# A change to a kernel

A Trainium2 kernel in raw Bass. Each change is traced through the code before it is run; then its result is given, and at the end why.

## The inputs

From the reference program:

~~~python
kernel_name = 'mk_dlrm_tower_d1_rec_r8_a25f33'
~~~

The reference program's inputs, by name, type and shape:

~~~text
dense_ctx: float32 [512, 16]
ids: int32 [512, 32]
tbl_0: float32 [125000, 64]
tbl_1: float32 [125000, 64]
tbl_2: float32 [125000, 64]
tbl_3: float32 [1250, 64]
tbl_4: float32 [1000, 64]
tbl_5: float32 [12500, 64]
tbl_6: float32 [12500, 64]
tbl_7: float32 [12500, 64]
tbl_8: float32 [1250, 64]
tbl_9: float32 [1250, 64]
tbl_10: float32 [1000, 64]
tbl_11: float32 [1250, 64]
tbl_12: float32 [1250, 64]
tbl_13: float32 [1000, 64]
tbl_14: float32 [1250, 64]
tbl_15: float32 [1250, 64]
tbl_16: float32 [1000, 64]
tbl_17: float32 [1250, 64]
tbl_18: float32 [1250, 64]
tbl_19: float32 [1000, 64]
tbl_20: float32 [1250, 64]
tbl_21: float32 [1250, 64]
tbl_22: float32 [1250, 64]
tbl_23: float32 [1250, 64]
tbl_24: float32 [1250, 64]
tbl_25: float32 [12500, 64]
tbl_26: float32 [1250, 64]
tbl_27: float32 [12500, 64]
tbl_28: float32 [12500, 64]
tbl_29: float32 [1250, 64]
tbl_30: float32 [12500, 64]
tbl_31: float32 [1250, 64]
W_top1: float32 [272, 512]
b_top1: float32 [512]
W_top2: float32 [512, 256]
b_top2: float32 [256]
W_top3: float32 [256, 1]
L0_rec_W0: float32 [128, 1024]
L0_rec_b0: float32 [128]
L0_rec_W1: float32 [128, 4096]
L0_rec_b1: float32 [128]
~~~

## The kernel

This version passes the check below.

~~~python
import concourse.bass as bass
from concourse import mybir
from contextlib import ExitStack
import numpy as np
B = 512
M = 32
D = 64
O = 128
HALF = M // 2
SHIFTS = 4
LAST = 4
QUART = HALF // 2
GRAM = QUART
OUTER, INNER, SQUARE, NEXT = 0, 16, 24, 32
NEAR = QUART * (QUART + 1) // 2
FAR = HALF
PAIRS = NEAR + 2 * FAR
COLS = PAIRS + GRAM + 1
VCOLS = NEAR + 1 + FAR
WIDE_Z = HALF + QUART
NEAR_X, FAR_X = QUART * WIDE_Z, QUART * HALF
UNIT = 32
SUB = UNIT // 2
GROUP = 8
UNITS = 4
CHUNK = UNIT * UNITS
CHUNKS = B // CHUNK
ALL = CHUNKS * UNITS
PER_GATHER = 128 // M
TILES = UNIT // PER_GATHER
NARROW = 2
BLOCKS = [(u, 2) for u in range(0, ALL - 2, 2)] + [(ALL - 2, 1), (ALL - 1, 1)]
TOP1, TOP2 = 512, 256
DENSE = 16
BANK = 512
W1_PARTS = (0, 2, 8, 16, 24, 32)
def build(nc, table, ids, base, w1t, w0p, w0x, w0g, cin_b, top1, top1d, top2, top3, b_top, dense, out):
    F32, I32 = mybir.dt.float32, mybir.dt.int32
    ALU, ACT = mybir.AluOpType, mybir.ActivationFunctionType
    with ExitStack() as ctx:
        def sb(name, cols, dt=F32):
            return ctx.enter_context(nc.sbuf_tensor(name, [128, cols], dt))
        def sem(name):
            return ctx.enter_context(nc.semaphore(name))
        def at(t, col, dims, part=0, parts=128):
            row = t[:, :].ap[0][0]
            return bass.AP(t[:, :].tensor, part * row + col, [[row, parts]] + dims)
        t_sb = sb("t_sb", 2 * COLS * CHUNK)
        coef = sb("coef", M * (NEAR_X + FAR_X))
        coef_t_at = COLS * CHUNK
        rows = sb("rows", UNITS * TILES * D)
        prod = [sb(f"prod{n}", SUB // 2 * 4 * COLS) for n in range(4)]
        xx = [sb(f"xx{n}", SUB * M) for n in range(2)]
        w1_sb = sb("w1_sb", M * O)
        w0g_sb = sb("w0g_sb", GRAM * O)
        ident = sb("ident", 128)
        stack = [sb(f"stack{n}", UNIT * n) for n in (1, 2)]
        acc_sb = [sb(f"acc_sb{n}", 2 * O) for n in range(2)]
        hid1 = [sb(f"hid1_{n}", TOP1) for n in range(2)]
        hid2 = [sb(f"hid2_{n}", TOP2) for n in range(2)]
        y_sb = sb("y_sb", B)
        cin_bias = sb("cin_bias", 4)
        top_bias = sb("top_bias", 6)
        top3_sb = sb("top3_sb", 2)
        idx = sb("idx", ALL * TILES, I32)
        cross = coef
        far_at = M * NEAR_X
        near_in, far_in = 0, 2 * 4 * (NEAR + 1)
        cross_in = far_in + 2 * 2 * 4 * FAR
        base_in = cross_in + 2 * 4 * QUART * WIDE_Z
        ids_in = base_in + idx.shape[1]
        w0p_at = coef_t_at + 128 * VCOLS
        w0x_at = w0p_at + 2 * 4 * VCOLS
        top1_at, top1d_at = 0, 2 * TOP1
        top2_at = top1d_at + TOP1
        dense_at = top2_at + 4 * TOP2
        z_at = dense_at + B
        psum = ctx.enter_context(nc.psum_tensor("psum", [128, 8 * BANK], F32))
        def bank(n, col=0, cols=BANK, part=0, parts=128):
            return psum[part:part + parts, n * BANK + col:n * BANK + col + cols]
        XT = (0, 6)
        ACC = 1
        TG = 2
        TOP = 7
        Z_BANK = [TOP] * 6 + [XT[0]] * 3
        C_BANKS = (TOP, ACC, TG, TG + 1)
        W_BANKS = (TG, TG + 1, TG + 2, TG + 3, ACC, TOP)
        ids_in_sb = sem("ids_in_sb")
        w0p_in_sb, w0x_in_sb = sem("w0p_in_sb"), sem("w0x_in_sb")
        w1_in_sb = [sem(f"w1_in_sb{n}") for n in range(len(W1_PARTS) - 1)]
        small_in_sb = sem("small_in_sb")
        top_in_sb = sem("top_in_sb")
        w0g_in_sb = sem("w0g_in_sb")
        idx_ready = sem("idx_ready")
        ident_zero, ident_ready = sem("ident_zero"), sem("ident_ready")
        gathered = [[sem(f"gathered{s}_{g}") for g in range(2)] for s in range(UNITS)]
        xt_done = sem("xt_done")
        xx_ready = sem("xx_ready")
        gram_ready = sem("gram_ready")
        prod_ready = sem("prod_ready")
        fills_ready = sem("fills_ready")
        w0_ready = sem("w0_ready")
        bias_ready = sem("bias_ready")
        t_done = sem("t_done")
        t_copied = [sem(f"t_copied{p}") for p in range(2)]
        packed = [sem(f"packed{b}") for b in range(len(BLOCKS))]
        block_done = sem("block_done")
        acc_copied = sem("acc_copied")
        z_done, z_copied = sem("z_done"), sem("z_copied")
        stack_ready = sem("stack_ready")
        u_done = sem("u_done")
        u_copied = sem("u_copied")
        fold_step = sem("fold_step")
        coef_tr = sem("coef_tr")
        coef_ready = [sem(f"coef_ready{n}") for n in range(2)]
        l1_done, l1_ready = sem("l1_done"), sem("l1_ready")
        l2_done, l2_ready = sem("l2_done"), sem("l2_ready")
        l3_done, l3_ready = sem("l3_done"), sem("l3_ready")
        stored = sem("stored")
        SLOTS = [(n, 2) for n in range(0, M, 2)]
        STEPS_W = (("near", 0), ("near", 1), ("far", 0), ("far", 1), ("near", 2), ("near", 3))
        for kind, n in STEPS_W:
            SLOTS += [(QUART * n + x, 2) for x in range(0, QUART, 2)] if kind == "near" else [(HALF * n + x, 4) for x in range(0, HALF, 4)]
        FIRST = M // 2
        V_GROUPS = -(-VCOLS // 4)
        COPIER = [n % 2 for n in range(V_GROUPS)]
        FOLD_ALL = 12
        TOP_DMAS = 6
        def wait(eng, s, n):
            if n > 0:
                eng.wait_ge(s, n)
        block = ctx.enter_context(nc.Block())
        def t_at(u):
            return u // UNITS % 2 * COLS * CHUNK + u % UNITS * UNIT
        BOTH, FIRST_GROUP, SECOND_GROUP = (0, 2), (0, 1), (1, 1)
        LAST_HALF = 2 * ALL - 1
        def copier(half, n):
            if half < 2 * NARROW or half == LAST_HALF - 1:
                return [(0, BOTH), (1, BOTH)] if n == 0 else []
            if half == LAST_HALF:
                return [(n, BOTH)]
            return [(1, FIRST_GROUP), (0, BOTH)] if n == 0 else [(1, SECOND_GROUP)]
        def copied(n, groups):
            halves = sum(copier(h, n) != [] for h in range(2 * NARROW, groups // 2))
            return (min(groups, 4 * NARROW) if n == 0 else 0) + halves
        def transpose_rows(pe, u, g):
            pe.wait_ge(gathered[u % UNITS][g], 16 * TILES // 2 * (u // UNITS + 1))
            for ready in (xx_ready, prod_ready):
                wait(pe, ready, 2 * (u - 1) + g + 1)
            for t in range(TILES // 4):
                c = (u % UNITS * TILES + TILES // 2 * g + 2 * t) * D
                last = pe.matmul(bank(XT[g], 128 * t, 128), rows[:, c:c + 2 * D], ident[:, :],
                                 is_transpose=True, start=True, stop=True)
            last.then_inc(xt_done, 1)
        def narrow_group(pe, u, v):
            g = v // 2
            p, x0 = prod[2 * (u % 2) + g], g * SUB // 2 * M
            for n in range(GROUP // 2):
                j = GROUP // 2 * (v % 2) + n
                x = x0 + j * M
                for k in range(2):
                    for e in range(2):
                        y = (4 * j + 2 * k + e) * COLS
                        for r in range(2):
                            last = pe.matmul(bank(TG + 2 * (v % 2) + r, n * COLS, COLS, 32 * (2 * e + k), M),
                                             xx[u % 2][D * r:D * (r + 1), x:x + M],
                                             p[D * r:D * (r + 1), y:y + COLS], start=True, stop=True)
            return last
        def wide_group(pe, u, v):
            g = v // 2
            p, x0 = prod[2 * (u % 2) + g], g * SUB // 2 * M
            for n in range(2):
                for i in range(2):
                    j = 4 * (v % 2) + 2 * i + n
                    x, y = x0 + j * M, 4 * j * COLS
                    for k in range(2):
                        for r in range(2):
                            last = pe.matmul(bank(TG + 2 * (v % 2) + r, 2 * n * COLS, 2 * COLS, 32 * (2 * i + k), M),
                                             xx[u % 2][D * r:D * (r + 1), x:x + M],
                                             p[D * r:D * (r + 1), y + 2 * k * COLS:y + 2 * (k + 1) * COLS],
                                             start=True, stop=True)
            return last
        def t_group(pe, u, v):
            if v % 2 == 0:
                pe.wait_ge(gram_ready, 2 * u + v // 2 + 1)
                pe.wait_ge(prod_ready, 2 * u + v // 2 + 1)
            for n in range(2 if u < NARROW or v % 2 == 0 else 0):
                wait(pe, t_copied[n], copied(n, 4 * u + v - (1 if u < NARROW else 0)))
            last = (narrow_group if u < NARROW else wide_group)(pe, u, v)
            last.then_inc(t_done, 1)
        def t_half(pe, u, g):
            t_group(pe, u, 2 * g)
            t_group(pe, u, 2 * g + 1)
        def narrow_copy(act, u, v):
            act.wait_ge(t_done, 4 * u + v + 1)
            src = at(psum, (TG + 2 * (v % 2)) * BANK, [[1, COLS], [BANK, 2], [COLS, GROUP // 2]])
            dst = at(t_sb, t_at(u) + v * GROUP // 2, [[CHUNK, COLS], [SUB, 2], [1, GROUP // 2]])
            act.activation(dst, src, ACT.Copy).then_inc(t_copied[0], 1)
        def wide_copy(eng, copy, n, u, g):
            mine = copier(2 * u + g, n)
            if not mine:
                return
            if u == UNITS and g == 0:
                eng.wait_ge(coef_tr, V_GROUPS)
            if u >= 2 * UNITS:
                eng.wait_ge(block_done, (u - 2 * UNITS) // 2 + 1)
            for p, (t, groups) in mine:
                eng.wait_ge(t_done, 4 * u + 2 * g + t + groups)
                for e in range(2):
                    src = at(psum, (TG + 2 * t) * BANK + e * COLS, [[1, COLS], [BANK, 2 * groups], [2 * COLS, 2]], D * p, D)
                    dst = at(t_sb, t_at(u) + g * SUB + GROUP * p + 4 * t, [[CHUNK, COLS], [2, 2 * groups], [1, 2]], D * e, D)
                    last = copy(dst, src)
            last.then_inc(t_copied[n], 1)
        def act_copy_t(act, u, g):
            if u < NARROW:
                narrow_copy(act, u, 2 * g)
                narrow_copy(act, u, 2 * g + 1)
            else:
                wide_copy(act, lambda o, i: act.activation(o, i, ACT.Copy), 0, u, g)
        def dve_copy_t(dve, u, g):
            wide_copy(dve, dve.tensor_copy, 1, u, g)
        def act_xx(act, u, g):
            act.wait_ge(xt_done, 2 * u + g + 1)
            wait(act, t_done, 4 * (u - 2) + 2 * (g + 1))
            x0 = g * SUB // 2 * M
            act.activation(xx[u % 2][:, x0:x0 + SUB // 2 * M], bank(XT[g], 0, SUB // 2 * M), ACT.Copy).then_inc(xx_ready, 1)
        def act_gram(act, u, g):
            act.wait_ge(xx_ready, 2 * u + g + 1)
            wait(act, t_done, 4 * (u - 2) + 2 * (g + 1))
            src = at(xx[u % 2], g * SUB // 2 * M, [[GRAM, 2 * SUB], [1, GRAM]])
            dst = at(prod[2 * (u % 2) + g], PAIRS, [[COLS, 2 * SUB], [1, GRAM]])
            act.activation(dst, src, ACT.Copy).then_inc(gram_ready, 1)
        def products(dve, u, g):
            p, x, x0 = prod[2 * (u % 2) + g], xx[u % 2], g * SUB // 2 * M
            dve.wait_ge(xt_done, 2 * u + g + 1)
            dve.wait_ge(xx_ready, 2 * u + g + 1)
            wait(dve, t_done, 4 * (u - 2) + 2 * (g + 1))
            def pairs(col, out, first, a, second, b):
                return dve.tensor_tensor(at(p, col, out), at(psum, XT[g] * BANK + a, first), at(x, x0 + b, second), ALU.mult)
            pairs(OUTER, [[COLS, 2 * SUB], [4, 4], [1, 4]], [[QUART, 2 * SUB], [1, 4], [0, 4]], 0,
                  [[QUART, 2 * SUB], [0, 4], [1, 4]], 4)
            pairs(INNER, [[COLS, 2 * SUB], [4, 2], [2, 2], [1, 2]], [[QUART, 2 * SUB], [4, 2], [1, 2], [0, 2]], 0,
                  [[QUART, 2 * SUB], [4, 2], [0, 2], [1, 2]], 2)
            pairs(SQUARE, [[COLS, 2 * SUB], [1, QUART]], [[QUART, 2 * SUB], [1, QUART]], 0,
                  [[QUART, 2 * SUB], [1, QUART]], 0)
            pairs(NEXT, [[COLS, 2 * SUB], [1, 4]], [[QUART, 2 * SUB], [2, 4]], 0, [[QUART, 2 * SUB], [2, 4]], 1)
            pairs(NEAR, [[COLS, 2 * SUB], [1, 2 * FAR]], [[HALF, SUB], [1, QUART], [0, QUART]], 0,
                  [[HALF, SUB], [0, QUART], [1, QUART]], QUART).then_inc(prod_ready, 1)
        Z_HALF, Z_QUART = (QUART, 0, 0, 0), (0, HALF, HALF, HALF)
        def w_bank(n):
            return W_BANKS[n % len(W_BANKS)]
        def w_bank_free(pe, n):
            wait(pe, u_copied, n - len(W_BANKS) + 1)
        def pair_products(pe, n):
            x0, count = SLOTS[n]
            w_bank_free(pe, n)
            if n == 0:
                pe.wait_ge(w0_ready, 1)
            for x in range(x0, x0 + count):
                if x in W1_PARTS:
                    pe.wait_ge(w1_in_sb[W1_PARTS.index(x)], 16)
                last = pe.matmul(bank(w_bank(n), (x - x0) * 4 * VCOLS, 4 * VCOLS), w1_sb[:, x * O:(x + 1) * O],
                                 at(t_sb, w0p_at + x // HALF * 4 * VCOLS, [[1, 4 * VCOLS]]), start=True, stop=True)
            last.then_inc(u_done, 1)
        def near_products(pe, n):
            x0, count = SLOTS[n]
            w_bank_free(pe, n)
            if n == FIRST:
                pe.wait_ge(w0_ready, 2)
            for x in range(x0, x0 + count):
                last = pe.matmul(bank(w_bank(n), (x - x0) * NEAR_X, NEAR_X), w1_sb[:, x * O:(x + 1) * O],
                                 at(t_sb, w0x_at + x // QUART * NEAR_X, [[1, NEAR_X]]), start=True, stop=True)
            last.then_inc(u_done, 1)
        def far_products(pe, n):
            x0, count = SLOTS[n]
            w_bank_free(pe, n)
            q = x0 // QUART ^ 1
            for x in range(x0, x0 + count):
                last = pe.matmul(bank(w_bank(n), (x - x0) * FAR_X, FAR_X), w1_sb[:, x * O:(x + 1) * O],
                                 at(t_sb, w0x_at + q * NEAR_X + Z_HALF[q], [[WIDE_Z, QUART], [1, HALF]]), start=True, stop=True)
            last.then_inc(u_done, 1)
        def copy_pairs(act, n):
            act.wait_ge(u_done, n + 1)
            src = at(psum, w_bank(n) * BANK, [[4 * VCOLS, 2], [VCOLS, 4], [1, VCOLS]])
            dst = at(t_sb, coef_t_at + SLOTS[n][0], [[1, 2], [M, 4], [128, VCOLS]])
            act.activation(dst, src, ACT.Copy).then_inc(u_copied, 1)
        def copy_cross(act, n):
            x0, count = SLOTS[n]
            c, size = (x0 * NEAR_X, 2 * NEAR_X) if count == 2 else (far_at + x0 * FAR_X, 4 * FAR_X)
            act.wait_ge(u_done, n + 1)
            act.activation(cross[:, c:c + size], bank(w_bank(n), 0, size), ACT.Copy).then_inc(u_copied, 1)
        def add_cross(dve, col, block, field, dims, src, src_dims):
            dst = coef_t_at + col * 128 + M * block + field
            return dve.tensor_tensor(at(t_sb, dst, dims), at(t_sb, dst, dims), at(cross, src, src_dims), ALU.add)
        def near_parts(q):
            k, e = divmod(q, 2)
            if q in (0, 3):
                return [(0, QUART if q == 0 else 0, WIDE_Z)]
            return [(Z_HALF[q], HALF * (1 - k), HALF), (Z_QUART[q], HALF * k + QUART * (1 - e), QUART)]
        def fold_near(dve, q, second):
            YS, XS, block, x = WIDE_Z, NEAR_X, 2 * (q % 2) + q // 2, q * QUART
            for z, f, n in near_parts(q):
                def add(col, dims, x_n, y_n, strides):
                    return add_cross(dve, col, block, f, [[128 * d, c] for d, c in dims] + [[1, n]],
                                     (x + x_n) * XS + y_n * YS + z, [[d, c] for d, (_, c) in zip(strides, dims)] + [[1, n]])
                add(OUTER, [(4, 4), (1, 4)], *((4, 0, (YS, XS)) if second else (0, 4, (XS, YS))))
                for m in (0, 4):
                    add(INNER + m, [(2, 2), (1, 2)], *((m + 2, m, (YS, XS)) if second else (m, m + 2, (XS, YS))))
                last = add(NEXT, [(1, 4)], *((1, 0) if second else (0, 1)), (2 * XS + 2 * YS,))
                if not second:
                    last = add(SQUARE, [(1, QUART)], 0, 0, (XS + YS,))
            last.then_inc(fold_step, 1)
        def fold_far(dve, k, second):
            def add(col, blocks, dims, x, a, src_dims):
                block = [[M * (blocks[1] - blocks[0]), len(blocks)]]
                return add_cross(dve, NEAR + 1 + col, blocks[0], HALF * (1 - k), block + dims + [[1, HALF]],
                                 far_at + (HALF * k + x) * FAR_X + a * HALF, src_dims + [[1, HALF]])
            for half in range(1 if k == 0 else 2):
                blocks, step = ((0, 1, 2, 3), 2) if k == 0 else ((1 - half, 3 - half), 4)
                if second:
                    for n in range(2):
                        last = add(n * QUART, blocks, [[128, QUART]], QUART, 2 * half + n, [[step * HALF, len(blocks)], [FAR_X, QUART]])
                else:
                    last = add(0, blocks, [[128, FAR]], 2 * half, 0, [[step * FAR_X, len(blocks)], [HALF, FAR]])
            last.then_inc(fold_step, 1)
        def copied_w(dve, step):
            dve.wait_ge(u_copied, FIRST + 4 * (step + 1))
        def transpose_coef(pe, n):
            if n == 0:
                pe.wait_ge(fold_step, FOLD_ALL)
            if n >= 4:
                pe.wait_ge(coef_ready[COPIER[n - 4]], COPIER[:n - 3].count(COPIER[n - 4]))
            for i in range(4 * n, min(4 * n + 4, VCOLS)):
                c = coef_t_at + i * 128
                last = pe.matmul(bank(C_BANKS[n % 4], (i - 4 * n) * 128, 128), t_sb[:, c:c + 128],
                                 ident[:, :], is_transpose=True, start=True, stop=True)
            last.then_inc(coef_tr, 1)
        def copy_coef(eng, copy, n):
            c = min(4, VCOLS - 4 * n) * O
            eng.wait_ge(coef_tr, n + 1)
            copy(coef[:, 4 * n * O:4 * n * O + c], bank(C_BANKS[n % 4], 0, c)).then_inc(coef_ready[COPIER[n]], 1)
        PARTS = (0, 13, 25, NEAR + 1, VCOLS)
        T_COL = [*range(NEAR), COLS - 1, *range(NEAR, NEAR + FAR)]
        def pack(sp, b):
            u, units = BLOCKS[b]
            for n in range(2):
                wait(sp, t_copied[n], copied(n, 4 * (u + units)))
            for e in range(2):
                for k in range(2):
                    dims = [[CHUNK, FAR], [1, units * UNIT]]
                    c, p = t_at(u) + NEAR * CHUNK, 2 * M * e + HALF * (1 - k)
                    sp.dma_start(at(t_sb, c, dims, p + M * (1 - k), HALF),
                                 at(t_sb, c + FAR * CHUNK, dims, p + M * k, HALF)).then_inc(packed[b], 16)
        def contract(pe, b, part):
            u, units = BLOCKS[b]
            if part == 0:
                for n in range(2):
                    wait(pe, t_copied[n], copied(n, 4 * (u + units)))
                wait(pe, acc_copied, b)
                for i in range(GRAM):
                    contract_tile(pe, b, i, GRAM, 0, PAIRS + i, w0g_sb[:, i * O:(i + 1) * O])
            if part == 3:
                pe.wait_ge(packed[b], 4 * 16)
            for i in range(PARTS[part], PARTS[part + 1]):
                last = contract_tile(pe, b, i, VCOLS, 1, T_COL[i], coef[:, i * O:(i + 1) * O])
            if part == 3:
                last.then_inc(block_done, 1)
        def contract_tile(pe, b, i, n, half, col, w):
            u, units = BLOCKS[b]
            width = units * UNIT
            places = 128 // width
            c, j = t_at(u) + col * CHUNK, i % places * width
            return pe.matmul(bank(ACC, half * O, O, j, width), t_sb[:, c:c + width], w,
                             start=i < places, stop=i >= n - places, tile_position=(0, j))
        def copy_acc(eng, copy, b):
            eng.wait_ge(block_done, b + 1)
            wait(eng, z_done, b - 1)
            copy(acc_sb[b % 2][:, :], bank(ACC, 0, 2 * O)).then_inc(acc_copied, 1)
        def z_out(b, n):
            width = BLOCKS[b][1] * UNIT
            return bank(Z_BANK[b], 2 * O + n * width, width)
        def sum_z(pe, b):
            if b == 0:
                pe.wait_ge(stack_ready, 2)
            pe.wait_ge(acc_copied, b + 1)
            if Z_BANK[b] == TOP:
                wait(pe, l3_ready, b // 2)
            wait(pe, z_copied, b)
            for n in range(2):
                last = pe.matmul(z_out(b, n), acc_sb[b % 2][:, n * O:(n + 1) * O], stack[BLOCKS[b][1] - 1][:, :],
                                 start=True, stop=True)
            last.then_inc(z_done, 1)
        def copy_z(act, b):
            act.wait_ge(z_done, b + 1)
            u, units = BLOCKS[b]
            for n in range(2):
                last = act.activation(at(w1_sb, z_at + n * B + u * UNIT, [[1, units * UNIT]]), z_out(b, n),
                                      ACT.Identity, bias=cin_bias[:, 2 + n:3 + n])
            last.then_inc(z_copied, 1)
        END = CHUNKS - 1
        L1_LAST = [bank(TG + j, 0, CHUNK) for j in range(TOP1 // 128)]
        L2_LAST = [bank(XT[0], 0, CHUNK), bank(ACC, 0, CHUNK)]
        L3_LAST = bank(TG, 0, CHUNK, 0, 1)
        Z_BLOCKS = [sum(u < UNITS * (c + 1) for u, units in BLOCKS) for c in range(CHUNKS)]
        def l1_out(c, j):
            return L1_LAST[j] if c == END else bank(TOP, j * CHUNK, CHUNK)
        def l2_out(c, j):
            return L2_LAST[j] if c == END else bank(TOP, j * CHUNK, CHUNK)
        def l3_out(c):
            return L3_LAST if c == END else bank(TOP, 2 * CHUNK, CHUNK, 0, 1)
        def l1(pe, c):
            if c == 0:
                pe.wait_ge(top_in_sb, TOP_DMAS * 16)
            def dense_part(j):
                pe.matmul(l1_out(c, j), w1_sb[:, top1d_at + 128 * j:top1d_at + 128 * (j + 1)],
                          w1_sb[:, dense_at + c * CHUNK:dense_at + (c + 1) * CHUNK], start=True, stop=False)
            for j in range(TOP1 // 128 if c == END else 0):
                dense_part(j)
            pe.wait_ge(z_copied, Z_BLOCKS[c])
            for j in range(TOP1 // 128):
                if c < END:
                    dense_part(j)
                for n in range(2):
                    w, z = top1_at + n * TOP1 + 128 * j, z_at + n * B + c * CHUNK
                    last = pe.matmul(l1_out(c, j), w1_sb[:, w:w + 128], w1_sb[:, z:z + CHUNK], start=False, stop=(n == 1))
                if c == END or j == TOP1 // 128 - 1:
                    last.then_inc(l1_done, 1)
        def l1_relu(act, c):
            for j in range(TOP1 // 128):
                act.wait_ge(l1_done, c + 1 + (j if c == END else 0))
                act.activation(hid1[c % 2][:, j * CHUNK:(j + 1) * CHUNK], l1_out(c, j), ACT.Relu,
                               bias=top_bias[:, j:j + 1]).then_inc(l1_ready, 1)
        def l2(pe, c):
            for j in range(TOP2 // 128):
                for n in range(TOP1 // 128):
                    if j == 0 and (c == END or n == 0):
                        pe.wait_ge(l1_ready, TOP1 // 128 * c + (n + 1 if c == END else TOP1 // 128))
                    w = top2_at + n * TOP2 + 128 * j
                    last = pe.matmul(l2_out(c, j), w1_sb[:, w:w + 128], hid1[c % 2][:, n * CHUNK:(n + 1) * CHUNK],
                                     start=(n == 0), stop=(n == 3))
                if c == END or j == TOP2 // 128 - 1:
                    last.then_inc(l2_done, 1)
        def l2_relu(act, c):
            for j in range(TOP2 // 128):
                act.wait_ge(l2_done, c + 1 + (j if c == END else 0))
                act.activation(hid2[c % 2][:, j * CHUNK:(j + 1) * CHUNK], l2_out(c, j), ACT.Relu,
                               bias=top_bias[:, 4 + j:5 + j]).then_inc(l2_ready, 1)
        def l3(pe, c):
            for n in range(TOP2 // 128):
                if c == END or n == 0:
                    pe.wait_ge(l2_ready, TOP2 // 128 * c + (n + 1 if c == END else TOP2 // 128))
                last = pe.matmul(l3_out(c), top3_sb[:, n:n + 1], hid2[c % 2][:, n * CHUNK:(n + 1) * CHUNK],
                                 start=(n == 0), stop=(n == 1))
            last.then_inc(l3_done, 1)
        def copy_y(act, c):
            act.wait_ge(l3_done, c + 1)
            act.activation(y_sb[0:1, c * CHUNK:(c + 1) * CHUNK], l3_out(c), ACT.Copy).then_inc(l3_ready, 1)
        EVEN = 12
        def top_step(u, n):
            c = (u - n) // UNITS
            return c if 0 <= c < END - 1 and u == UNITS * c + n else None
        @block.sync
        def _(sp):
            sp.dma_start(at(t_sb, ids_in, [[1, idx.shape[1]]]).bitcast(I32), ids).then_inc(ids_in_sb, 16)
            sp.dma_start(at(t_sb, near_in, [[1, cross_in - near_in]]), w0p).then_inc(w0p_in_sb, 16)
            for n, (x0, x1) in enumerate(zip(W1_PARTS, W1_PARTS[1:])):
                sp.dma_start(w1_sb[:, x0 * O:x1 * O], w1t[:, x0 * O:x1 * O]).then_inc(w1_in_sb[n], 16)
            sp.dma_start(at(t_sb, cross_in, [[1, base_in - cross_in]]), w0x).then_inc(w0x_in_sb, 16)
            sp.dma_start(cin_bias[:, 0:2], cin_b).then_inc(small_in_sb, 16)
            sp.dma_start(top_bias[:, :], b_top).then_inc(small_in_sb, 16)
            sp.dma_start(w0g_sb[:, :], w0g).then_inc(w0g_in_sb, 16)
            sp.wait_ge(u_done, len(SLOTS))
            sp.dma_start(top3_sb[:, :], top3).then_inc(top_in_sb, 16)
            pack(sp, 0)
            sp.wait_ge(t_done, 4 * 3)
            sp.dma_start(w1_sb[:, top1_at:top1_at + TOP1], top1[:, 0:TOP1]).then_inc(top_in_sb, 16)
            sp.wait_ge(t_done, 4 * 4)
            sp.dma_start(w1_sb[:, top1_at + TOP1:top1_at + 2 * TOP1], top1[:, TOP1:2 * TOP1]).then_inc(top_in_sb, 16)
            pack(sp, 1)
            sp.wait_ge(t_done, 4 * 5)
            sp.dma_start(w1_sb[:, top2_at:top2_at + 4 * TOP2], top2).then_inc(top_in_sb, 16)
            sp.wait_ge(t_done, 4 * 6)
            sp.dma_start(w1_sb[:, top1d_at:top1d_at + TOP1], top1d).then_inc(top_in_sb, 16)
            sp.dma_start(w1_sb[:, dense_at:dense_at + B], dense).then_inc(top_in_sb, 16)
            for b in range(2, len(BLOCKS)):
                pack(sp, b)
            sp.wait_ge(l3_ready, CHUNKS)
            sp.dma_start(out, y_sb[0:1, :]).then_inc(stored, 16)
            sp.wait_ge(stored, 16)
        @block.gpsimd
        def _(pool):
            pool.memset(ident[:, :], 0.0).then_inc(ident_zero, 1)
            pool.wait_ge(ident_zero, 1)
            pool.affine_select(out=ident[:, :], in_=ident[:, :], compare_op=ALU.not_equal, fill=1.0, base=0,
                               pattern=[[-1, 128]], channel_multiplier=1).then_inc(ident_ready, 1)
            pool.wait_ge(idx_ready, 1)
            for u in range(ALL):
                s = u % UNITS
                for n in range(TILES):
                    if u >= UNITS and n % (TILES // 2) == 0:
                        pool.wait_ge(xt_done, 2 * (u - UNITS) + n // (TILES // 2) + 1)
                    c = (s * TILES + n) * D
                    g = u * TILES + n
                    pool.indirect_dma_start(rows[:, c:c + D], None, table[:, :],
                                            bass.IndirectOffsetOnAxis(ap=idx[:, g:g + 1], axis=0))\
                        .then_inc(gathered[s][n // (TILES // 2)], 16)
        @block.tensor
        def _(pe):
            pe.wait_ge(ident_ready, 1)
            for n in range(10):
                pe.matmul(bank(TG, 0, 128), ident[:, :], ident[:, :], start=True, stop=True)
            for n in range(FIRST):
                if n == 9:
                    transpose_rows(pe, 0, 0)
                pair_products(pe, n)
            transpose_rows(pe, 0, 1)
            for step, (kind, _) in enumerate(STEPS_W):
                for n in range(FIRST + 4 * step, FIRST + 4 * (step + 1)):
                    (near_products if kind == "near" else far_products)(pe, n)
                    if n in (FIRST + 6, FIRST + 10):
                        transpose_rows(pe, 1, (FIRST + 6, FIRST + 10).index(n))
                    if n == FIRST + 21:
                        transpose_rows(pe, 2, 0)
            pe.wait_ge(u_copied, len(SLOTS))
            pe.wait_ge(fills_ready, 1)
            for u in range(NARROW):
                t_half(pe, u, 0)
                t_half(pe, u, 1)
            transpose_rows(pe, 2, 1)
            for n in range(V_GROUPS):
                if n == C_BANKS.index(TG):
                    pe.wait_ge(t_copied[0], copied(0, 4 * NARROW - 1))
                transpose_coef(pe, n)
            for n in range(2):
                wait(pe, coef_ready[n], COPIER.count(n))
            pe.wait_ge(w0g_in_sb, 16)
            for u in range(2, EVEN):
                b = u // 2 - 1
                for g in range(2):
                    if b == 0:
                        contract(pe, b, 2 * (u % 2) + g)
                    if u < EVEN - 1:
                        transpose_rows(pe, u + 1, g)
                    t_half(pe, u, g)
                    if u == EVEN - 1:
                        transpose_rows(pe, u + 1, g)
                    if b > 0:
                        contract(pe, b, 2 * (u % 2) + g)
                    if g == 0 and top_step(u, 7) is not None:
                        l1(pe, top_step(u, 7))
                    if g == 1 and top_step(u, 7) is not None:
                        l2(pe, top_step(u, 7))
                    if g == 0 and top_step(u, 8) is not None:
                        l3(pe, top_step(u, 8))
                if u % 2 == 0 and b >= 1:
                    sum_z(pe, b - 1)
            t_half(pe, 12, 0)
            l3(pe, 1)
            contract(pe, 5, 0)
            transpose_rows(pe, 13, 0)
            sum_z(pe, 4)
            t_half(pe, 12, 1)
            contract(pe, 5, 1)
            contract(pe, 5, 2)
            transpose_rows(pe, 13, 1)
            t_half(pe, 13, 0)
            contract(pe, 5, 3)
            transpose_rows(pe, 14, 0)
            sum_z(pe, 5)
            t_half(pe, 13, 1)
            l1(pe, 2)
            transpose_rows(pe, 14, 1)
            t_half(pe, 14, 0)
            contract(pe, 6, 0)
            contract(pe, 6, 1)
            transpose_rows(pe, 15, 0)
            t_half(pe, 14, 1)
            contract(pe, 6, 2)
            transpose_rows(pe, 15, 1)
            contract(pe, 6, 3)
            t_half(pe, 15, 0)
            for part in range(4):
                contract(pe, 7, part)
            t_half(pe, 15, 1)
            sum_z(pe, 6)
            l2(pe, 2)
            contract(pe, 8, 0)
            contract(pe, 8, 1)
            sum_z(pe, 7)
            contract(pe, 8, 2)
            l3(pe, 2)
            contract(pe, 8, 3)
            sum_z(pe, 8)
            l1(pe, 3)
            l2(pe, 3)
            l3(pe, 3)
        @block.scalar
        def _(act):
            def plain(o, i):
                return act.activation(o, i, ACT.Copy)
            act.dma_start(at(t_sb, base_in, [[1, idx.shape[1]]]).bitcast(I32), base).then_inc(ids_in_sb, 16)
            for n in range(FIRST):
                if n == 9:
                    act_xx(act, 0, 0)
                    act_gram(act, 0, 0)
                copy_pairs(act, n)
            act_xx(act, 0, 1)
            act_gram(act, 0, 1)
            for n in range(FIRST, len(SLOTS)):
                if n in (FIRST + 7, FIRST + 11):
                    act_xx(act, 1, (FIRST + 7, FIRST + 11).index(n))
                    act_gram(act, 1, (FIRST + 7, FIRST + 11).index(n))
                copy_cross(act, n)
            def copies(u, g):
                act_copy_t(act, u, g)
            def fields_in(u, g):
                act_xx(act, u, g)
                act_gram(act, u, g)
            for u in range(NARROW):
                copies(u, 0)
                copies(u, 1)
                fields_in(2, u)
            for n in range(V_GROUPS):
                if COPIER[n] == 0:
                    copy_coef(act, plain, n)
            act.wait_ge(bias_ready, 1)
            for u in range(2, EVEN):
                if u % 2 == 0 and u >= 4:
                    copy_acc(act, plain, u // 2 - 2)
                for g in range(2):
                    if u < EVEN - 1:
                        fields_in(u + 1, g)
                        copies(u, g)
                    else:
                        copies(u, g)
                        fields_in(u + 1, g)
                    if g == 0 and top_step(u, 7) is not None:
                        l1_relu(act, top_step(u, 7))
                    if g == 1 and top_step(u, 7) is not None:
                        l2_relu(act, top_step(u, 7))
                    if g == 0 and top_step(u, 8) is not None:
                        copy_y(act, top_step(u, 8))
                if u % 2 == 0 and u >= 4:
                    copy_z(act, u // 2 - 2)
            copy_acc(act, plain, 4)
            copies(12, 0)
            copy_y(act, 1)
            fields_in(13, 0)
            copy_z(act, 4)
            copies(12, 1)
            fields_in(13, 1)
            copies(13, 0)
            copy_acc(act, plain, 5)
            fields_in(14, 0)
            copy_z(act, 5)
            copies(13, 1)
            fields_in(14, 1)
            l1_relu(act, 2)
            copies(14, 0)
            fields_in(15, 0)
            copies(14, 1)
            fields_in(15, 1)
            copy_acc(act, plain, 6)
            copies(15, 0)
            copies(15, 1)
            copy_z(act, 6)
            l2_relu(act, 2)
            copy_z(act, 7)
            copy_y(act, 2)
            copy_z(act, 8)
            l1_relu(act, 3)
            l2_relu(act, 3)
            copy_y(act, 3)
        @block.vector
        def _(dve):
            dve.wait_ge(ids_in_sb, 32)
            n = idx.shape[1]
            dve.tensor_tensor(idx[:, :], at(t_sb, ids_in, [[1, n]]).bitcast(I32),
                              at(t_sb, base_in, [[1, n]]).bitcast(I32), ALU.add).then_inc(idx_ready, 1)
            dve.wait_ge(w0p_in_sb, 16)
            for n, c, w, by in ((NEAR + 1, 0, near_in, 0), (FAR, NEAR + 1, far_in, 4 * FAR)):
                size = 4 * n * (2 if by else 1)
                last = dve.tensor_tensor(at(t_sb, w0p_at + c, [[4 * VCOLS, 2], [VCOLS, 4], [1, n]]),
                                         at(t_sb, w, [[by, 2], [n, 4], [1, n]]),
                                         at(t_sb, w + size, [[by, 2], [n, 4], [1, n]]), ALU.add)
            last.then_inc(w0_ready, 1)
            for n in range(8):
                last = dve.memset(at(prod[n // 2], COLS * (1 + SUB * (n % 2)) - 1, [[COLS, SUB]]), 1.0)
            last.then_inc(fills_ready, 1)
            dve.wait_ge(fills_ready, 1)
            products(dve, 0, 0)
            dve.wait_ge(w0x_in_sb, 16)
            n = 4 * QUART * WIDE_Z
            dve.tensor_tensor(at(t_sb, w0x_at, [[1, n]]), at(t_sb, cross_in, [[1, n]]),
                              at(t_sb, cross_in + n, [[1, n]]), ALU.add).then_inc(w0_ready, 1)
            products(dve, 0, 1)
            dve.wait_ge(ident_ready, 1)
            dve.tensor_tensor(stack[1][:, :], ident[:, 0:2 * UNIT], ident[:, 2 * UNIT:4 * UNIT], ALU.add)\
                .then_inc(stack_ready, 1)
            dve.wait_ge(stack_ready, 1)
            dve.tensor_tensor(stack[0][:, :], stack[1][:, 0:UNIT], stack[1][:, UNIT:2 * UNIT], ALU.add)\
                .then_inc(stack_ready, 1)
            dve.wait_ge(small_in_sb, 32)
            dve.tensor_scalar(cin_bias[:, 2:4], cin_bias[:, 0:2], float(D), None, ALU.mult).then_inc(bias_ready, 1)
            copied_w(dve, 0)
            fold_near(dve, 0, False)
            dve.wait_ge(fold_step, 1)
            fold_near(dve, 0, True)
            copied_w(dve, 1)
            fold_near(dve, 1, False)
            dve.wait_ge(fold_step, 3)
            fold_near(dve, 1, True)
            products(dve, 1, 0)
            products(dve, 1, 1)
            copied_w(dve, 2)
            fold_far(dve, 0, False)
            dve.wait_ge(fold_step, 5)
            fold_far(dve, 0, True)
            copied_w(dve, 3)
            fold_far(dve, 1, False)
            dve.wait_ge(fold_step, 7)
            fold_far(dve, 1, True)
            copied_w(dve, 4)
            fold_near(dve, 2, False)
            dve.wait_ge(fold_step, 9)
            fold_near(dve, 2, True)
            copied_w(dve, 5)
            fold_near(dve, 3, False)
            dve.wait_ge(fold_step, 11)
            fold_near(dve, 3, True)
            for n in range(V_GROUPS):
                if COPIER[n] == 1:
                    copy_coef(dve, dve.tensor_copy, n)
            products(dve, 2, 0)
            products(dve, 2, 1)
            for u in range(2, ALL - 1):
                for g in range(2):
                    dve_copy_t(dve, u, g)
                    products(dve, u + 1, g)
            copy_acc(dve, dve.tensor_copy, 7)
            dve_copy_t(dve, ALL - 1, 0)
            dve_copy_t(dve, ALL - 1, 1)
            copy_acc(dve, dve.tensor_copy, 8)
def _near():
    out = np.zeros((2, 2, NEAR, 2), np.int64)
    for e in range(2):
        for k in range(2):
            at = [(a, 4 + b) for a in range(4) for b in range(4)]
            at += [(4 * n + a, 4 * n + 2 + b) for n in range(2) for a in range(2) for b in range(2)]
            at += [(h, h) for h in range(QUART)] + [(2 * h, 2 * h + 1) for h in range(4)]
            out[e, k] = np.array(at) + HALF * k + QUART * e
    return out.reshape(4, NEAR, 2)
def _far():
    out = np.zeros((2, 2, 2, FAR, 2), np.int64)
    for x_half in range(2):
        k = 1 - x_half
        for e in range(2):
            for half in range(2):
                a = QUART // 2 * e + 2 * half
                out[x_half, e, k ^ half] = [(HALF * k + a + m // QUART, HALF * k + QUART + m % QUART) for m in range(FAR)]
    return out.reshape(2, 4, FAR, 2)
def _cross():
    out = np.zeros((4, QUART, WIDE_Z, 2), np.int64)
    for q in range(4):
        other = [HALF * (1 - q // 2) + n for n in range(HALF)]
        near = [(q ^ 1) * QUART + n for n in range(QUART)]
        for y in range(QUART):
            out[q, y] = [(q * QUART + y, z) for z in (near + other if q == 0 else other + near)]
    return out
def kernel(**inputs):
    import concourse.bacc as bacc
    from concourse import mybir as _mybir
    from concourse.bass_utils import run_bass_kernel_spmd
    a = {name: np.asarray(x) for name, x in inputs.items()}
    tables = [a[f"tbl_{f}"] for f in range(M)]
    starts = np.cumsum([0] + [t.shape[0] for t in tables])[:-1].astype(np.int32)
    ids = np.concatenate([
        a["ids"][:NARROW * UNIT].reshape(NARROW, 2, TILES // 2, PER_GATHER, M).transpose(3, 4, 0, 2, 1).reshape(128, -1),
        a["ids"][NARROW * UNIT:].reshape(-1, 2, 2, 2, 2, 2, M).transpose(2, 5, 6, 0, 1, 3, 4).reshape(128, -1)], axis=1)
    base = np.ascontiguousarray(np.broadcast_to(np.tile(starts, PER_GATHER)[:, None], ids.shape))
    w0 = a["L0_rec_W0"].reshape(O, M, M)
    w1 = a["L0_rec_W1"].reshape(O, M, O)
    def both(at):
        return np.stack([w0[:, at[..., 0], at[..., 1]], w0[:, at[..., 1], at[..., 0]]], axis=1)
    near = _near()
    w0n = np.zeros((O, 2, 4, NEAR + 1), w0.dtype)
    w0n[..., :NEAR] = both(near)
    w0n[:, 1, :, :NEAR][:, near[..., 0] == near[..., 1]] = 0
    w0n[:, 0, 0, NEAR] = a["L0_rec_b0"]
    w0p = np.concatenate([w0n.reshape(O, -1), both(_far()).reshape(O, -1)], axis=1)
    w0x = both(_cross())
    w0g = w0.reshape(O, M, 2, 2, GRAM).transpose(3, 2, 1, 4, 0).reshape(128, GRAM * O)
    arrays = {
        "table": np.concatenate(tables, axis=0),
        "ids": ids,
        "base": base,
        "w1t": w1.transpose(2, 1, 0).reshape(O, M * O),
        "w0p": w0p,
        "w0x": w0x.reshape(O, -1),
        "w0g": w0g,
        "cin_b": np.stack([a["L0_rec_b0"], a["L0_rec_b1"]], axis=1),
        "top1": a["W_top1"][:2 * O].reshape(2, O, TOP1).transpose(1, 0, 2).reshape(O, -1),
        "top1d": np.pad(a["W_top1"][2 * O:], ((0, 128 - DENSE), (0, 0))),
        "top2": a["W_top2"].reshape(4, 128, TOP2).transpose(1, 0, 2).reshape(128, -1),
        "top3": a["W_top3"].reshape(2, 128).T,
        "b_top": np.concatenate([a["b_top1"].reshape(4, 128), a["b_top2"].reshape(2, 128)], axis=0).T,
        "dense": np.pad(a["dense_ctx"].T, ((0, 128 - DENSE), (0, 0))),
    }
    arrays = {name: np.ascontiguousarray(x) for name, x in arrays.items()}
    nc = bacc.Bacc("TRN2", target_bir_lowering=False, num_devices=1)
    args = [nc.dram_tensor(name, x.shape, _mybir.dt.from_np(x.dtype), kind="ExternalInput").ap()
            for name, x in arrays.items()]
    out = nc.dram_tensor("out", (4, B // 4), _mybir.dt.float32, kind="ExternalOutput").ap()
    build(nc, *args, out)
    r = run_bass_kernel_spmd(nc, [arrays], core_ids=[0])
    return r.results[0]["out"].reshape(B, 1)
~~~

## The check

Each version is built for the chip and then run in the instruction-level simulator with its race detector on. The run must end, and the outputs must be finite and agree with the reference within bounds. A version can fail by a data race, a semaphore race, a deadlock, NaN or inf, wrong values, a read of memory that it has not written, or a refusal by the build. The simulator fills memory that was never written with NaN and refuses most reads of bytes that still belong to an earlier tile.

## Change 1, to the kernel above

~~~diff
--- before.py
+++ after.py
@@ -82,7 +82,6 @@
         ACC = 1
         TG = 2
         TOP = 7
-        Z_BANK = [TOP] * 6 + [XT[0]] * 3
         C_BANKS = (TOP, ACC, TG, TG + 1)
         W_BANKS = (TG, TG + 1, TG + 2, TG + 3, ACC, TOP)
         ids_in_sb = sem("ids_in_sb")
@@ -378,13 +377,12 @@
             copy(acc_sb[b % 2][:, :], bank(ACC, 0, 2 * O)).then_inc(acc_copied, 1)
         def z_out(b, n):
             width = BLOCKS[b][1] * UNIT
-            return bank(Z_BANK[b], 2 * O + n * width, width)
+            return bank(TOP, 2 * O + n * width, width)
         def sum_z(pe, b):
             if b == 0:
                 pe.wait_ge(stack_ready, 2)
             pe.wait_ge(acc_copied, b + 1)
-            if Z_BANK[b] == TOP:
-                wait(pe, l3_ready, b // 2)
+            wait(pe, l3_ready, min(b // 2, END))
             wait(pe, z_copied, b)
             for n in range(2):
                 last = pe.matmul(z_out(b, n), acc_sb[b % 2][:, n * O:(n + 1) * O], stack[BLOCKS[b][1] - 1][:, :],
@@ -455,7 +453,7 @@
         def copy_y(act, c):
             act.wait_ge(l3_done, c + 1)
             act.activation(y_sb[0:1, c * CHUNK:(c + 1) * CHUNK], l3_out(c), ACT.Copy).then_inc(l3_ready, 1)
-        EVEN = 12
+        EVEN = 10
         def top_step(u, n):
             c = (u - n) // UNITS
             return c if 0 <= c < END - 1 and u == UNITS * c + n else None
@@ -539,11 +537,8 @@
                 for g in range(2):
                     if b == 0:
                         contract(pe, b, 2 * (u % 2) + g)
-                    if u < EVEN - 1:
-                        transpose_rows(pe, u + 1, g)
+                    transpose_rows(pe, u + 1, g)
                     t_half(pe, u, g)
-                    if u == EVEN - 1:
-                        transpose_rows(pe, u + 1, g)
                     if b > 0:
                         contract(pe, b, 2 * (u % 2) + g)
                     if g == 0 and top_step(u, 7) is not None:
@@ -554,42 +549,56 @@
                         l3(pe, top_step(u, 8))
                 if u % 2 == 0 and b >= 1:
                     sum_z(pe, b - 1)
+            t_half(pe, 10, 0)
+            contract(pe, 4, 0)
+            contract(pe, 4, 1)
+            transpose_rows(pe, 11, 0)
+            t_half(pe, 10, 1)
+            contract(pe, 4, 2)
+            sum_z(pe, 3)
+            contract(pe, 4, 3)
+            l1(pe, 1)
+            transpose_rows(pe, 11, 1)
+            t_half(pe, 11, 0)
+            l2(pe, 1)
+            t_half(pe, 11, 1)
+            l3(pe, 1)
+            transpose_rows(pe, 12, 0)
+            sum_z(pe, 4)
+            contract(pe, 5, 0)
+            contract(pe, 5, 1)
+            transpose_rows(pe, 12, 1)
             t_half(pe, 12, 0)
-            l3(pe, 1)
-            contract(pe, 5, 0)
+            contract(pe, 5, 2)
+            contract(pe, 5, 3)
+            t_half(pe, 12, 1)
             transpose_rows(pe, 13, 0)
-            sum_z(pe, 4)
-            t_half(pe, 12, 1)
-            contract(pe, 5, 1)
-            contract(pe, 5, 2)
+            sum_z(pe, 5)
+            l1(pe, 2)
+            t_half(pe, 13, 0)
             transpose_rows(pe, 13, 1)
-            t_half(pe, 13, 0)
-            contract(pe, 5, 3)
+            l2(pe, 2)
+            t_half(pe, 13, 1)
             transpose_rows(pe, 14, 0)
-            sum_z(pe, 5)
-            t_half(pe, 13, 1)
-            l1(pe, 2)
-            transpose_rows(pe, 14, 1)
-            t_half(pe, 14, 0)
+            l3(pe, 2)
             contract(pe, 6, 0)
             contract(pe, 6, 1)
+            t_half(pe, 14, 0)
+            transpose_rows(pe, 14, 1)
+            contract(pe, 6, 2)
+            contract(pe, 6, 3)
+            t_half(pe, 14, 1)
             transpose_rows(pe, 15, 0)
-            t_half(pe, 14, 1)
-            contract(pe, 6, 2)
+            sum_z(pe, 6)
+            for part in range(3):
+                contract(pe, 7, part)
+            t_half(pe, 15, 0)
             transpose_rows(pe, 15, 1)
-            contract(pe, 6, 3)
-            t_half(pe, 15, 0)
+            contract(pe, 7, 3)
+            t_half(pe, 15, 1)
+            sum_z(pe, 7)
             for part in range(4):
-                contract(pe, 7, part)
-            t_half(pe, 15, 1)
-            sum_z(pe, 6)
-            l2(pe, 2)
-            contract(pe, 8, 0)
-            contract(pe, 8, 1)
-            sum_z(pe, 7)
-            contract(pe, 8, 2)
-            l3(pe, 2)
-            contract(pe, 8, 3)
+                contract(pe, 8, part)
             sum_z(pe, 8)
             l1(pe, 3)
             l2(pe, 3)
@@ -628,12 +637,8 @@
                 if u % 2 == 0 and u >= 4:
                     copy_acc(act, plain, u // 2 - 2)
                 for g in range(2):
-                    if u < EVEN - 1:
-                        fields_in(u + 1, g)
-                        copies(u, g)
-                    else:
-                        copies(u, g)
-                        fields_in(u + 1, g)
+                    fields_in(u + 1, g)
+                    copies(u, g)
                     if g == 0 and top_step(u, 7) is not None:
                         l1_relu(act, top_step(u, 7))
                     if g == 1 and top_step(u, 7) is not None:
@@ -642,31 +647,43 @@
                         copy_y(act, top_step(u, 8))
                 if u % 2 == 0 and u >= 4:
                     copy_z(act, u // 2 - 2)
+            copy_acc(act, plain, 3)
+            copies(10, 0)
+            fields_in(11, 0)
+            copies(10, 1)
+            copy_z(act, 3)
             copy_acc(act, plain, 4)
+            l1_relu(act, 1)
+            fields_in(11, 1)
+            copies(11, 0)
+            l2_relu(act, 1)
+            copies(11, 1)
+            copy_y(act, 1)
+            fields_in(12, 0)
+            copy_z(act, 4)
+            fields_in(12, 1)
             copies(12, 0)
-            copy_y(act, 1)
+            copy_acc(act, plain, 5)
+            copies(12, 1)
             fields_in(13, 0)
-            copy_z(act, 4)
-            copies(12, 1)
+            copy_z(act, 5)
+            l1_relu(act, 2)
+            copies(13, 0)
             fields_in(13, 1)
-            copies(13, 0)
-            copy_acc(act, plain, 5)
+            l2_relu(act, 2)
+            copies(13, 1)
             fields_in(14, 0)
-            copy_z(act, 5)
-            copies(13, 1)
+            copy_y(act, 2)
+            copies(14, 0)
             fields_in(14, 1)
-            l1_relu(act, 2)
-            copies(14, 0)
+            copy_acc(act, plain, 6)
+            copies(14, 1)
             fields_in(15, 0)
-            copies(14, 1)
+            copy_z(act, 6)
+            copies(15, 0)
             fields_in(15, 1)
-            copy_acc(act, plain, 6)
-            copies(15, 0)
             copies(15, 1)
-            copy_z(act, 6)
-            l2_relu(act, 2)
             copy_z(act, 7)
-            copy_y(act, 2)
             copy_z(act, 8)
             l1_relu(act, 3)
             l2_relu(act, 3)
~~~

### Trace

1. Hunks in order.
 - `Z_BANK` is deleted. `z_out` always names `bank(TOP, 2 * O + ...)`, PSUM bank 7.
 - `sum_z` always waits `l3_ready >= min(b // 2, END)`.
 - `EVEN` goes from 12 to 10, so the PE and ACT loops cover u=2..9. The u == EVEN-1 special orders go away in both.
 - The PE tail is rewritten for units 10..15, blocks 4..8 and top chunks 1..3.
 - The ACT tail is rewritten to match. SP, Pool and DVE are unchanged.

2. Names. `Z_BANK` was used only in `z_out` and `sum_z`, and both uses are replaced. `END = CHUNKS - 1` = 3 stands after the `def sum_z`, but is bound before any block body calls it. No unbound name appears.

3. Completeness.
 - The PE loop at u=9 issues `transpose_rows(10, 0/1)`, and the tail starts with `t_half(10,0)`. The tail has transposes 11..15 with both g, each once, and halves 10..15, each once.
 - Contracts: the loop does blocks 0..3 (u=8,9 is b=3), and the tail does 4..8 with four parts each.
 - `sum_z`: the loop does 0,1,2 (u=4,6,8), the tail 3..8.
 - `top_step(u,7)` is non-None only at u=7 and `top_step(u,8)` only at u=8, both c=0. The tail holds chunks 1,2,3 of l1, l2 and l3.
 - ACT: `copy_acc` 0..2 in the loop and 3..6 in the tail, 7 and 8 on DVE. `copy_z` is 0..2 then 3..8. `fields_in` is up to 10 in the loop, then 11..15. `copies` 10..15 are complete, and the relus and `copy_y` 1..3 are there. Semaphore totals are therefore kept.

4. Does bank TOP now collide? Chunk c<3 writes all 512 columns in `l1_out`, and z sits at columns 256..383.
 - `sum_z(4)` waits l3_ready>=2, so `copy_y(1)` has finished. `sum_z(5)` waits the same 2 and z_copied 5.
 - `l1(2)` waits `z_copied >= Z_BLOCKS[2]` = 6 before its first matmul, since for c<END `dense_part` follows the wait.
 - `sum_z(6)`, `(7)` and `(8)` wait l3_ready>=3, that is `copy_y(2)`, which is the last reader of TOP's top-network data. Each also waits `z_copied >= b`, so the ACT read of the previous z is over before the next write.
 - Chunk 3 uses banks 2..5, then 0 and 1, then 2. Inside chunks 1 and 2, `l2` waits the full l1_ready and `l3` the full l2_ready. The bank is ordered throughout.

5. Can `min(b // 2, END)` be unreachable? b=6 needs 3. PE issues `l3(2)` before `contract(6,0)` and `sum_z(6)`. ACT's `copy_y(2)` follows `fields_in(14,0)`, whose `transpose_rows(14,0)` is issued just before `l3(2)`. For b=8, 4 is capped to 3, where 4 would have needed `copy_y(3)`. Reachable.

6. PE and ACT at units 10 and 11.
 - `contract(4,0)` needs acc_copied 4. ACT's `copy_acc(3)` is first in its tail and needs block_done 4 (loop u=9) and z_done 2.
 - `transpose_rows(11,0)` needs xx_ready and prod_ready 21, from unit 10. `t_half(10,1)` needs halves through 20 copied: ACT `copies(10,0)` comes second.
 - `sum_z(3)` needs z_copied 3 and l3_ready 1, both from the loop. `l1(1)` needs z_copied 4: ACT first passes `fields_in(11,0)` (xt_done 23, issued) and `copies(10,1)` (t_done 44, issued), then `copy_z(3)`.
 - `copy_acc(4)` needs block_done 5 from `contract(4,3)`, issued before `l1(1)`. `l1_relu(1)` follows, then `fields_in(11,1)` with xt_done 24, issued after `l1(1)`.
 - `l2(1)` needs l1_ready 8, met. `t_half(11,1)` needs `copies(11,0)`, which ACT runs before `l2_relu(1)`. `l3(1)` needs l2_ready 4. ACT `copies(11,1)` and `copy_y(1)` find their producers already issued. No cycle.

7. DVE, whose order is fixed as copy(11,0), products(12,0), copy(11,1), products(12,1). Could products(12,0) hold back something PE needs before `transpose_rows(12,0)`? `t_half(11,1)` needs prod_ready 24 and copies through half 22 only, both earlier in DVE order. `contract(5,0)` needs half 23, but stands after `transpose_rows(12,0)`, and ACT's `fields_in(12,0)` comes right after `copy_y(1)`. `sum_z(4)` finds acc_copied 5. This closes too.

8. Units 12 and 13.
 - ACT runs `copy_z(4)` (sum_z(4) issued), then `fields_in(12,1)` (xt_done 26, issued before `t_half(12,0)`), then `copies(12,0)` with block_done>=3.
 - `copy_acc(5)` needs block_done 6 from `contract(5,3)`, issued before `t_half(12,1)`, which itself needs only half 24. `fields_in(13,0)`, `copy_z(5)` and `l1_relu(2)` match PE's transpose(13,0), `sum_z(5)` and `l1(2)`.
 - `t_half(13,0)` needs copies of half 25, earlier on ACT. `l2(2)` needs l1_ready 12. `t_half(13,1)` needs gram_ready 28, given by `fields_in(13,1)` before `l2_relu(2)`. `l3(2)` needs l2_ready 6. Consistent.

9. Units 14 and 15.
 - `contract(6,0)` needs half 27; DVE reaches it after products(14,0), with xt_done 29 issued. `t_half(14,0)`, transpose(14,1) and `contract(6,3)` precede the ACT waits of `copies(14,0)`, `fields_in(14,1)` and `copy_acc(6)` (block_done 7, z_done 5).
 - `t_half(14,1)` needs half 28. `sum_z(6)` then needs acc_copied 7. ACT's intervening `copies(14,1)` and `fields_in(15,0)` have their producers issued before `copy_z(6)`.
 - `contract(7,0)` needs groups 60, halves through 29: both engines get there. `t_half(15,1)` needs half 30, ACT only by `copier`, done by `copies(15,0)`.
 - `contract(7,3)` needs packed[7], and SP waits only on groups 60. DVE's `copy_acc(7)` needs block_done 8, issued before `t_half(15,1)`, then copies half 31.
 - `sum_z(7)` needs z_copied 7 from `copy_z(6)`. `contract(8,0)` needs groups 64 and acc_copied 8.

10. Mixed increments of `acc_copied`: can DVE's `copy_acc(7)` count ahead of ACT's `copy_acc(6)`? It waits block_done 8, and `contract(7,0)` waits acc_copied 7 first. Ordered. `acc_sb[1]` is overwritten after z_done 6 and `acc_sb[0]` after z_done 7, each the last reader.

11. Reuse elsewhere.
 - Unit 12 overwrites unit 4's place in `t_sb`; block_done>=3 covers block 2, and unit 14 waits 4 for block 3.
 - XT[g] is rewritten only after xx_ready and prod_ready of the previous unit, its two readers.
 - Banks 2..5 in `l1(3)`, whose dense part precedes the z_copied 9 wait: `contract(8,0)` already waited for all t copies. Bank 0 in `l2(3)`: its last readers are covered by the prod_ready and gram_ready waits of `t_half(15,0)`. XT[0] no longer carries z at all. ACC in `l2(3)`: `sum_z(8)` waited acc_copied 9.
 - ACC accumulation: the Trainium skill's PSUM page says `first_mm` clears bits over the bank and written quadrants. `t_half`, `l1` and the transposes between contract parts touch other banks, and blocks stay sequential, so no partial sum loses its bits.

12. Weighing. The riskiest access is the z of blocks 6..8 in bank TOP beside chunk 2's top network. It is closed by `wait(pe, l3_ready, min(b // 2, END))`, with z_copied for the z-to-z reuse. The hand-made interleaving met no cycle on PE, ACT, DVE or SP. The forecast is a pass, with leftover risk in a miscounted wait.

Verdict before the run: it passes the check (chance of passing: 93 in 100).

### Result

The version passed the check.

## Why change 1 passed

A near version deadlocked:

~~~text
DeadlockException: Deadlock detected!
simulate(): machine quiescent with 7 timeline(s) still parked — deadlock:
  Core 0: PE waits for ACT, ACT waits for PE.
  Core 0: PE is stuck at I-2226 (EventSemaphore, just before kernel.py:388): l3_ready (Sem157) is 1 and must be >= 2. ACT I-3364 (Activation, kernel.py:455) would add 1, but comes 7 instructions after I-3354, where ACT is stuck; 2 more instructions would add to it.
  Core 0: ACT is stuck at I-3354 (Activation, kernel.py:395): z_done (Sem143) is 4 and must be >= 5. PE I-2228 (Matmult, kernel.py:388) would add 1, but comes 2 instructions after I-2226, where PE is stuck; 4 more instructions would add to it.
[cut]
~~~

From that version to this one:

~~~diff
--- before.py
+++ after.py
@@ -562,8 +562,8 @@
             t_half(pe, 11, 0)
             l2(pe, 1)
-            sum_z(pe, 4)
             t_half(pe, 11, 1)
             l3(pe, 1)
             transpose_rows(pe, 12, 0)
+            sum_z(pe, 4)
             contract(pe, 5, 0)
             contract(pe, 5, 1)
@@ -658,8 +658,8 @@
             copies(11, 0)
             l2_relu(act, 1)
-            copy_z(act, 4)
             copies(11, 1)
             copy_y(act, 1)
             fields_in(12, 0)
+            copy_z(act, 4)
             fields_in(12, 1)
             copies(12, 0)
~~~

The place that could most easily have broken is block 4's z in bank TOP beside chunk 1's top network. In `sum_z`, `wait(pe, l3_ready, min(b // 2, END))` asks for 2 at b = 4, and only `copy_y(act, 1)` supplies the second increment. `copy_y` waits `l3_done` 2, from `l3(pe, 1)`.

The passing order issues `l3(pe, 1)` before `sum_z(pe, 4)`, and on ACT `copy_y(act, 1)` before `copy_z(act, 4)`. The increment that `sum_z(pe, 4)` waits for, in `copy_y(act, 1)`, is therefore ahead of the wait of `copy_z(act, 4)` on ACT's queue, and the `l3(pe, 1)` that feeds `copy_y` is ahead of the wait of `sum_z(pe, 4)` on PE's.

The near version had both pairs reversed. Its message shows PE stuck with `l3_ready` at 1, needing 2, and ACT stuck with `z_done` at 4, needing 5. The add to `l3_ready` (I-3364) lies 7 instructions past ACT's stop, and the add to `z_done` (I-2228) lies 2 past PE's.

From the code, both moves are needed (half moves not run). With only the ACT move, `copy_y` waits for an `l3(pe, 1)` queued behind `sum_z(pe, 4)`. With only the PE move, `sum_z(pe, 4)` waits for a `copy_y` queued behind `copy_z(act, 4)`.

The deciding rule comes from the code and the message: an in-order queue parked on a wait cannot reach its own later increment. The original kernel had the safe order too, with `l3(pe, 1)` ahead of `sum_z(pe, 4)` and `copy_y(act, 1)` ahead of `copy_z(act, 4)`.

On a chip. No chip run of this version is shown, and a pass in the simulator leaves that open.

The trace in hindsight. The forecast was right. Step 4 set out the `l3_ready` rule, and steps 6 to 8 walked both tails through the critical stretch. The reachability of `sum_z(pe, 4)` was not closed in so many words. Step 5 tested the `l3_ready` wait for b = 6 and b = 8. Step 7 noted only that `sum_z(4)` "finds acc_copied 5", without pairing its `l3_ready` 2 with `l3(pe, 1)` and `copy_y(act, 1)`. Step 6's remark that `copy_y(1)` finds its producer issued supplies half of that, and step 12 named blocks 6 to 8 as the riskiest. The result settles, for the simulator, the leftover doubt about a miscounted wait.

To carry over. When hand-ordered queues are rearranged and a bank is shared under a semaphore such as `l3_ready`, check for each wait value that its increment is reachable on the other engine without passing a wait fed from behind the first one. Check both engines' orders together.
